# A change to a kernel

A Trainium2 kernel in raw Bass. Each change is traced through the code before it is run; then its result is given, and at the end why.

## The inputs

From the reference program:

~~~python
kernel_name = 'mk_gnn_preln_d1_gnn_r8_f63f50'
~~~

The reference program's inputs, by name, type and shape:

~~~text
x: float32 [12500, 64]
src: int32 [400000]
dst: int32 [400000]
edge_attr_3: float32 [400000, 3]
L0_gnn_W_node: float32 [3, 64, 64]
L0_gnn_W_e1: float32 [3, 3, 64]
L0_gnn_b_e1: float32 [3, 64]
L0_gnn_W_e2: float32 [3, 64, 64]
L0_gnn_b_e2: float32 [3, 64]
L0_gnn_Wa1: float32 [3, 131, 64]
L0_gnn_ba1: float32 [3, 64]
L0_gnn_Wa2: float32 [3, 64, 1]
L0_gnn_ba2: float32 [3, 1]
L0_gnn_bias: float32 [3, 64]
L0_gnn_ln_g: float32 [3, 64]
L0_gnn_ln_b: float32 [3, 64]
~~~

## The kernel

This version passes the check below. Parts that the changes do not touch are left out, as marked.

~~~python
from contextlib import ExitStack
import numpy as np
import concourse.bass as bass
from concourse import mybir
F32 = mybir.dt.float32
BF16 = mybir.dt.bfloat16
I32 = mybir.dt.int32
I16 = mybir.dt.int16
ALU = mybir.AluOpType
ACT = mybir.ActivationFunctionType
AX = mybir.AxisListType
P = 128
TILES = 5
EDGES = P * TILES
WIN = 32
WIN_BITS = 5
PARTS = 3
PICK = PARTS * WIN
TERMS = 6
SLOTS = 4
AHEAD = SLOTS - 1
GB = 7
LB = 2
# ... lines 24 to 28 left out
NUMBERS = 6
PREP = 12
BEYOND_STEPS = 9
def gnn_kernel(nc, x, src_t, dst_t, dst, eattr_t, w_node, w_node_t, w_e1, b_e1, w_e2, b_e2,
               wa1, ba1, wa2, ba2, bias, ln_g, ln_b, ident, ones, window_row, part_mask, ones_bf, first_node, out):
    N, C = x.shape
    L = w_node.shape[0]
    E = dst.shape[0]
    S = E // EDGES
    ROUNDS = S // SLOTS
    T = E // P
    BLOCKS = -(-N // P)
    GROUPS = BLOCKS // GB
    LGROUPS = BLOCKS // LB
    ROWS = LB * P
    LATEST = latest(S, N)
    LOOPED = len(looped(S, N))
    NPAD = BLOCKS * P
    FULL = N // P
    REST = N - FULL * P
# ... lines 49 to 51 left out
    SP_ROWS = S // 5
# ... lines 53 to 55 left out
    A = eattr_t.shape[0]
    MSG = TILES * 3 * C
    ATTR = TERMS * A
    K = PICK + ATTR + PARTS
    BOTTOM = slice(PICK, P)
    SPLIT = 625 if (A * E // P) % 625 == 0 else A * E // P // 15
    SPLITS = A * E // P // SPLIT
    assert SPLITS * SPLIT * P == A * E and 6 * SPLIT <= SLOTS * MSG and K <= P and PICK % 32 == 0
    ctx = ExitStack()
    with ctx:
        sb = lambda name, shape, dt=F32: ctx.enter_context(nc.sbuf_tensor(name, shape, dt))
        ps = lambda name, shape: ctx.enter_context(nc.psum_tensor(name, shape, F32))
        sem = lambda name: ctx.enter_context(nc.semaphore(name))
        dram = lambda name, shape, dt=F32: nc.dram_tensor(name, shape, dt, kind="Internal").ap()
        table = dram("gather_table", [2 * NPAD, 2 * C])
        ptable = dram("p_table", [L * NPAD, PARTS, C], BF16)
        attr_d = dram("attr_parts", [PARTS, A * E], BF16)
        rel_d = dram("dst_minus_base", [S, EDGES], I16)
        number_d = dram("supertile_numbers", [NUMBERS, S])
        acc = sb("acc", [P, max(NPAD, 8200 + T)])
        h = sb("h", [P, BLOCKS, C])
        src_all = sb("src_all", [P, T + AHEAD * TILES], I32)
# ... lines 78 to 84 left out
        idn = sb("idn", [P, P])
        iota_w = sb("iota_w", [P, WIN])
        pidx = sb("pidx", [P, 1])
        eps_c = sb("eps_c", [P, 1])
        wn = sb("wn", [C + 1, L, 3 * C])
        wnt = sb("wnt", [C, L, C])
        wab = sb("wab", [C, L, 2 * C])
        mask = sb("mask", [P, PARTS])
        wraw = sb("wraw", [P, L, 2 * C])
# ... lines 94 to 97 left out
        wo = sb("wo", [P, L, C])
        every = sb("every", [P, L, 4 * C + 3])
        ba2_all = sb("ba2_all", [P, L])
        cur = sb("cur", [P, 4 * C + 3])
        idx = sb("idx", [P, SLOTS, TILES], I32)
        msg_all = sb("msg_all", [P, SLOTS * TILES * 3 * C])
# ... lines 104 to 108 left out
        ain = msg_all[:, 0:2 * SPLIT].rearrange("p (u n) -> p u n", u=2)
# ... lines 110 to 119 left out
        hs = sb("hs", [P, 2, GB, C])
        hT = sb("hT", [C + 1, 2, GB * P])
        tabs = sb("tabs", [P, 2, GB, 3 * C])
        plow = sb("plow", [P, GB, C])
        pparts = sb("pparts", [P, 2, GB, PARTS, C], BF16)
        accs = sb("accs", [P, 2, ROWS])
        o1 = sb("o1", [P, GB, C])
        o2 = sb("o2", [P, GB, C])
        st = sb("st", [P, 4, GB])
        p1 = sb("p1", [P, 2, LB, C])
        p2 = sb("p2", [P, 2, LB, C])
        pst = sb("pst", [P, 2, 4, LB])
        zeros = sb("zeros", [P, ROWS])
        xg = sb("xg", [P, 2, LB, C])
        zr_ps = ps("zr_ps", [P, 4, 512])
# ... lines 135 to 140 stand in the diff
        s_base_w = sem("base_written")
        s_base_r = sem("base_read")
        s_prep = sem("dst_tables_ready")
# ... lines 144 to 150 stand in the diff
        s_zero = sem("acc_zeroed")
        s_hs = sem("h_staged")
        s_tr = sem("h_transposed")
        s_ht = sem("hT_ready")
        s_tab = sem("table_product_ready")
        s_tabs = sem("table_staged")
        s_pp = sem("p_split_step")
        s_ai = [sem(f"attributes_landed{u}") for u in range(2)]
        s_as_ = sem("attribute_split_step")
        s_ao = [sem(f"attribute_parts_written{u}") for u in range(2)]
        s_we = sem("edge_weights_step")
        s_wer = sem("edge_weights_laid_out")
        s_tw = [sem(f"table_written{u}") for u in range(2)]
        s_idx = sem("indices_laid_out")
        s_mark = sem("waits_passed")
        s_gat = [sem(f"gathered{k}") for k in range(SLOTS)]
        s_ld = [sem(f"edge_loads_landed{k}") for k in range(SLOTS)]
# ... lines 168 to 180 left out
        s_bs = sem("beyond_step")
        s_bi = sem("beyond_vector_step")
        s_as = sem("acc_staged")
        s_clear = sem("acc_group_cleared")
        s_up = sem("update_product_ready")
        s_ua = sem("update_step_a")
        s_var = sem("variance_ready")
        s_root = sem("root_ready")
        s_ub = sem("update_step_b")
# ... lines 190 to 193 left out
        s_lt = sem("new_tables_step")
        s_lw = [sem(f"new_tables_written{u}") for u in range(2)]
        s_xg = [sem(f"x_group_landed{u}") for u in range(2)]
        s_o = sem("output_group_ready")
        s_out = [sem(f"output_written{u}") for u in range(2)]
        s_blank = sem("odd_layers_table_blank")
        s_cur = sem(
"layer_constants_ready")
# ... lines 202 to 208 stand in the diff
            return l * S + s + (START + 1)
        def freed(l, s, ring):
            return l * S + s + (START + 1 - ring)
        def uses(l, i, k):
            return l * (ROUNDS + (k == 0)) + i
        def mark(eng):
            eng.sem_inc(s_mark, 1)
        def supertiles(eng, stages, nodes=()):
            last = S - 1 + max((lag for lag, _ in stages), default=0)
            def rounds(i, first):
                for k in range(SLOTS):
                    for lag, body in stages:
                        body(i + (k - lag) // SLOTS, i * SLOTS + (k - lag), (k - lag) % SLOTS)
# ... lines 222 to 230 left out
            per = STRIDE // SLOTS
            plain = min(LATEST * per, ROUNDS) if nodes else ROUNDS
            with eng.Fori(1, plain) as i:
                rounds(i, None)
            if nodes and LOOPED:
                with eng.Fori(LATEST, LATEST + LOOPED) as g:
                    for r in range(per):
                        rounds(g * per + r, (g, r))
            for n in range(ROUNDS * SLOTS, last + 1):
                for lag, body in stages:
                    if n - lag < S:
                        body((n - lag) // SLOTS, n - lag, (n - lag) % SLOTS)
            turns = sorted((STRIDE * (e // 2 * 2) + at + e % 2, e, order) for e in range(len(AFTER))
# ... lines 244 to 249 stand in the diff
            return l * LGROUPS + q + (1 - u)
        def composite(l):
            return upd_ps[0:C, l // 2, (l % 2) * 2 * C:(l % 2 + 1) * 2 * C]
        def update_bank(u):
            return (upd_ps, out_ps)[u][:, 0, :]
        def transpose_bank(u):
            return (upd_ps, out_ps)[u][0:C, 1, 0:ROWS]
        def acc_group(q):
            return acc[:, bass.ds(q * ROWS, ROWS)]
        def h_group(q):
            return h[:, bass.ds(q * LB, LB), :]
        def beyond(eng, l, body):
            mark(eng)
# ... lines 263 to 275 left out
        def tab_view():
            return zr_ps[:, :, :].rearrange("p b (u f) -> p (b u) f", u=2)
# ... lines 278 to 281 left out
        def dst_flat(): return acc[0:SP_ROWS, 0:5 * EDGES].bitcast(I32)
        def st_rel(): return acc[0:SP_ROWS, 3200:3200 + 5 * EDGES // 2].bitcast(I16)
        def number(r): return acc[0:SP_ROWS, 4800:4800 + NUMBERS * 5].rearrange("p (r n) -> p r n", n=5)[:, r, :]
        def numbers(): return acc[0:SP_ROWS, 4800:4800 + NUMBERS * 5].rearrange("p (r n) -> p r n", n=5)
        def st_base(): return acc[0:SP_ROWS, 4840:4845]
        def st_top(): return acc[0:SP_ROWS, 4845:4850]
        def st_first(): return acc[0:SP_ROWS, 4850:4855]
        def st_next(): return acc[0:SP_ROWS, 4855:4860]
        def off_all(): return acc[:, 5000:5000 + S]
        def number_row(r): return acc[0:1, 5640 + (r - 2) * S:5640 + (r - 1) * S]
        def dst_cols(): return acc[:, 8200:8200 + T].bitcast(I32)
        wa2_c, bias_c, g_c, b_c = (cur[:, n * C:(n + 1) * C] for n in range(4))
# ... lines 294 to 347 stand in the diff
                    sp.dma_start(ain[:, 1 - u, :], flat_in[:, bass.ds(c * SPLIT + SPLIT, SPLIT)]).then_inc(s_ai[1 - u], 16)
# ... lines 349 to 370 stand in the diff
                for u in range(2):
                    sp.wait_ge(s_lw[u], l * TURNS[u] * 32 + 16)
                sp.wait_ge(s_acc, done(l, -1))
                mark(sp)
                attr_rows = attr_d.rearrange("t (a e) -> (t a) e", a=A)
                def loads(s, k, p_row, landed):
                    sp.dma_start(rel[k][:, :], rel_d[bass.ds(s, 1), :].to_broadcast([PICK, EDGES])).then_inc(landed, 16)
                    sp.dma_start(right[0:PICK, k, 0:C], ptable[bass.ds(p_row, WIN)].rearrange("n t c -> (n t) c")).then_inc(landed, 16)
                    at = PICK
                    for parts in range(PARTS, 0, -1):
                        sp.dma_start(left[k][at:at + parts * A, :],
                                     attr_rows[0:parts * A, bass.ds(s * EDGES, EDGES)]).then_inc(landed, 16)
                        at += parts * A
                def window(s, v, c):
                    node = sp.value_load(start_i[0:1, bass.ds(s, 1)], min_val=0, max_val=N + WIN)
                    sp.wait_ge(s_bs, c * BEYOND_STEPS + 1)
                    row_ = nc.s_assert_within(node + v * WIN + l * NPAD, 0, L * NPAD - WIN)
# ... lines 388 to 391 left out
                def step(i, s, k):
                    base = sp.value_load(base_i[0:1, bass.ds(s, 1)], min_val=0, max_val=N - 1)
                    sp.wait_ge(s_zr, freed(l, s, SLOTS))
# ... lines 395 to 399 left out
        def _(pool):
            pool.memset(wraw[:, :, :], 0.0)
            pool.memset(wn[:, :, :], 0.0)
            pool.memset(h[:, FULL, :], 0.0).then_inc(s_const, 1)
            pool.memset(src_all[:, T:], 0)
# ... lines 405 to 407 left out
            pool.memset(eps_c[:, :], EPS)
            for l in range(L):
                pool.memset(every[:, l, 4 * C + 1:4 * C + 2], 0.0 if l < L - 1 else -3.0e38)
                pool.memset(every[:, l, 4 * C + 2:4 * C + 3], float(l % 2 * NPAD))
            pool.iota(iota_w[:, :], pattern=[[1, WIN]], base=0, channel_multiplier=0,
                      allow_small_or_imprecise_dtypes=True).then_inc(s_const, 1)
            for u in range(2):
# ... lines 415 to 421 stand in the diff
                pool.tensor_tensor(low, whole, out_parts(0), ALU.subtract).then_inc(chain, 1)
                pool.wait_ge(chain, n + 2)
                mark(pool)
                pool.tensor_copy(out_parts(1), low).then_inc(chain, 1)
                pool.wait_ge(chain, n + 3)
                pool.tensor_tensor(out_parts(2), low, out_parts(1), ALU.subtract).then_inc(chain, 1)
            def split_chunk(c, i, u):
                pool.wait_ge(s_ai[u], 16 * i + 16)
                pool.wait_ge(s_ao[u], 16 * i + 16)
                pool.wait_ge(s_as_, 4 * c + 1)
                mark(pool)
                split(lambda t: apart[:, u, t, :], ain[:, u, :], alow[:, :], s_as_, 4 * c + 1)
            with pool.Fori(0, SPLITS // 2) as c2:
                for u in range(2):
                    split_chunk(c2 * 2 + u, c2, u)
            split_chunk(SPLITS - 1, SPLITS // 2, 0)
# ... lines 438 to 452 stand in the diff
                for u in range(2):
                    pool.wait_ge(s_lw[u], l * TURNS[u] * 32 + 16)
                mark(pool)
                def gather(k, landed):
                    for j in range(TILES):
                        pool.indirect_dma_start(
                            out=msg[k][:, j, 0:2 * C], out_offset=None, in_=table,
                            in_offset=bass.IndirectOffsetOnAxis(ap=idx[:, k, j:j + 1], axis=0)).then_inc(landed, 16)
                def window(s, v, c):
                    pool.wait_ge(s_bs, c * BEYOND_STEPS + 2)
                    mark(pool)
# ... lines 464 to 466 left out
                def step(i, s, k):
                    pool.wait_ge(s_idx, l * COPIES + s + 1)
                    pool.wait_ge(s_sc, freed(l, s, SLOTS))
                    mark(pool)
                    gather(k, s_gat[k])
# ... lines 472 to 495 stand in the diff
                def index_rows(k, s):
                    return act.activation(idx[:, k, :], src_all[:, bass.ds(s * TILES, TILES)], ACT.Identity,
                                          bias=row_c)
                def window(s, v, c):
                    act.wait_ge(s_bs, c * BEYOND_STEPS + 1)
                    index_rows(0, s).then_inc(s_bs, 1)
                    act.wait_ge(s_bs, c * BEYOND_STEPS + 4)
                    act.activation(msg[0][:, :, 2 * C:3 * C], r_part(0), ACT.Relu).then_inc(s_bs, 1)
                    act.wait_ge(s_bs, c * BEYOND_STEPS + 6)
                    act.activation(a[:, 0, :], logit[:, 0, :], ACT.Sigmoid, bias=ba2_c).then_inc(s_bs, 1)
                beyond(act, l, window)
                act.wait_ge(s_bi, l + 1)
                def lay_out(i, s, k):
                    act.wait_ge(s_zsum, freed(l, s, SLOTS))
# ... lines 510 to 512 left out
                def take_r(i, s, k):
                    act.wait_ge(s_zr, done(l, s))
                    act.wait_ge(s_sc, freed(l, s, SLOTS))
                    act.activation(msg[k][:, :, 2 * C:3 * C], r_part(k % 2), ACT.Relu).then_inc(s_r, 1)
                def attention(i, s, k):
                    act.wait_ge(s_log, done(l, s))
                    act.wait_ge(s_ahot, freed(l, s, 2))
                    act.activation(a[:, k % 2, :], logit[:, k % 2, :], ACT.Sigmoid, bias=ba2_c).then_inc(s_a, 1)
# ... lines 521 to 523 left out
                def stage_acc(q, u, v, s):
                    act.wait_ge(s_acc, done(l, s))
                    act.wait_ge(s_up, group_freed(l, q, u))
                    act.copy(accs[:, u, :], acc_group(q)).then_inc(s_as, 1)
# ... lines 528 to 545 left out
                def take_hT(q, u, v, s):
                    with act.If(l < L - 1):
                        act.wait_ge(s_ltr, group_done(l, q))
                        act.wait_ge(s_ltp, group_freed(l, q, u))
                        act.copy(hT[0:C, u, 0:ROWS], transpose_bank(u)).then_inc(s_lht, 1)
                    act.nop()
                def store(q, u, v, s):
                    with act.If(l < L - 1):
                        rows = lambda t, row: t[bass.ds(row, ROWS)].rearrange("(b p) f -> p b f", p=P)
                        act.wait_ge(s_lt, (l * LGROUPS + q + 1) * TSTEPS + 1)
                        act.dma_start(rows(table, ((l + 1) & 1) * NPAD + q * ROWS), tabs[:, u, 0:LB, 0:2 * C]).then_inc(s_lw[u], 16)
                        act.dma_start(rows(ptable.rearrange("n t c -> n (t c)"),
                                           nc.s_assert_within(l * NPAD + (q * ROWS + NPAD), 0, L * NPAD - ROWS)),
                                      pparts[:, u, 0:LB, :, :].rearrange("p b t c -> p b (t c)")).then_inc(s_lw[u], 16)
                    act.nop()
                    with act.If(l > L - 2):
                        act.wait_ge(s_o, q + 2)
                        if isinstance(q, int) and q == LGROUPS - 1:
                            act.dma_start(out[FULL * P - P:FULL * P, :], tabs[:, u, 0, 0:C]).then_inc(s_out[u], 16)
                            act.dma_start(out[FULL * P:N, :], tabs[0:REST, u, 1, 0:C]).then_inc(s_out[u], 16)
                        else:
                            act.dma_start(out[bass.ds(q * ROWS, ROWS)].rearrange("(b p) c -> p b c", p=P),
                                          tabs[:, u, 0:LB, 0:C]).then_inc(s_out[u], 16)
# ... lines 569 to 572 left out
        def _(pe):
            pe.sem_inc(s_zr, START)
            pe.sem_inc(s_sc, START)
            pe.wait_ge(s_in, IN_DMAS * 16)
            for s_ in (s_up, s_ltr, s_ltp):
                pe.sem_inc(s_, 1)
            pe.wait_ge(s_w, W_DMAS)
            for l in range(L):
                t = pe.matmul(composite(l),
                              wnt[:, l, :], wab[:, l, :], start=True, stop=True)
# ... lines 583 to 602 stand in the diff
                pe.wait_ge(s_wer, l + 1)
                def zr_product(par, k):
                    for j in range(TILES):
                        t = pe.matmul(zr_tile(par, j), left[k][0:K, j * P:(j + 1) * P], right[0:K, k, :],
                                      start=True, stop=True)
                    return t
                def message_sum(par, k):
                    for j in range(TILES):
                        t = pe.matmul(out_ps[:, par, 0:WIN], msg[k][:, j, C:3 * C], ahot[:, par, j, :],
                                      start=(j == 0), stop=(j == TILES - 1))
                    return t
                def window(s, v, c):
                    pe.wait_ge(s_bs, c * BEYOND_STEPS + 3)
                    zr_product(0, 0).then_inc(s_bs, 1)
                    pe.wait_ge(s_bs, c * BEYOND_STEPS + 8)
                    message_sum(0, 0).then_inc(s_bs, 1)
# ... lines 619 to 637 left out
                def table_product(q, u, v, s):
                    with pe.If(l < L - 1):
                        pe.wait_ge(s_lhs, group_done(l, q))
                        mark(pe)
                        for j in range(LB):
                            t = pe.transpose(transpose_bank(u)[:, j * P:(j + 1) * P], hs[:, u, j, :], idn[:, :])
                        t.then_inc(s_ltr, 1)
                        pe.wait_ge(s_lht, group_done(l, q))
                        for j in range(LB):
                            at = LB * C + j * 3 * C
                            t = pe.matmul(update_bank(u)[:, at:at + 3 * C], hT[:, u, j * P:(j + 1) * P],
                                          wn[:, bass.ds(l, 1), :], start=True, stop=True)
                        t.then_inc(s_ltp, 1)
                    pe.nop()
                supertiles(pe, [(0, products), (2, sums)], [(3, update_product), (9, table_product)])
# ... lines 653 to 659 stand in the diff
            dve.tensor_tensor(number(4), st_top(), st_base(), ALU.subtract).then_inc(s_fl, 1)
            dve.tensor_tensor(number(5), st_base(), st_first(), ALU.is_lt).then_inc(s_fl, 1)
            dve.tensor_tensor(number(2), st_base(), st_first(), ALU.max).then_inc(s_fl, 1)
            dve.tensor_scalar(st_next(), st_base(), float(WIN), None, ALU.add).then_inc(s_fl, 1)
            dve.wait_ge(s_fl, 6)
            dve.scalar_tensor_tensor(number(0), number(5), -float(LATE), st_base(), ALU.mult, ALU.add).then_inc(s_fl, 1)
            dve.scalar_tensor_tensor(number(3), number(5), -float(WIN), st_next(), ALU.mult, ALU.add).then_inc(s_fl, 1)
            dve.tensor_scalar(number(1), number(5), float(LATE - WIN), float(WIN), ALU.mult, ALU.add).then_inc(s_fl, 1)
# ... lines 668 to 673 stand in the diff
            dve.tensor_tensor(low(wlow), low(wraw), low(wpart)[:, 0], ALU.subtract).then_inc(s_we, 1)
            dve.wait_ge(s_we, 2)
            dve.tensor_copy(low(wpart)[:, 1], low(wlow)).then_inc(s_we, 1)
            dve.wait_ge(s_we, 3)
            dve.tensor_tensor(low(wpart)[:, 2], low(wlow), low(wpart)[:, 1], ALU.subtract).then_inc(s_we, 1)
            dve.tensor_scalar(low(wsel)[:, 0], low(wpart)[:, 0], mask[BOTTOM, 0:1], None, ALU.mult).then_inc(s_we, 1)
            dve.wait_ge(s_we, 5)
            dve.scalar_tensor_tensor(low(wsel)[:, 1], low(wpart)[:, 1], mask[BOTTOM, 1:2], low(wsel)[:, 0],
                                     ALU.mult, ALU.add).then_inc(s_we, 1)
            dve.wait_ge(s_we, 6)
            dve.scalar_tensor_tensor(low(wrow), low(wpart)[:, 2], mask[BOTTOM, 2:3], low(wsel)[:, 1],
                                     ALU.mult, ALU.add).then_inc(s_we, 1)
            dve.wait_ge(s_we, 7)
            dve.tensor_copy(wo[0:C, :, :], idn[0:C, 0:C].unsqueeze(1).to_broadcast([C, L, C])).then_inc(s_prep, 1)
            dve.wait_ge(s_base_r, 48)
            dve.tensor_tensor(rel_all[:, :].rearrange("p (s j) -> p s j", j=TILES),
                              dst_cols().rearrange("p (s j) -> p s j", j=TILES),
                              off_all().unsqueeze(2).to_broadcast([P, S, TILES]), ALU.subtract).then_inc(s_prep, 1)
# ... lines 692 to 697 left out
            dve.tensor_copy(number_row(4), first_i[0:1, :]).then_inc(s_prep, 1)
            dve.wait_ge(s_prep, 7)
            dve.tensor_tensor(number_row(2), number_row(4), number_row(5), ALU.add).then_inc(s_prep, 1)
            dve.wait_ge(s_prep, 8)
            dve.tensor_copy(more_i[0:1, :], number_row(2)).then_inc(s_prep, 1)
            dve.tensor_tensor_scan(number_row(3), number_row(2), number_row(2), 0.0, ALU.add, ALU.bypass).then_inc(s_prep, 1)
# ... lines 704 to 710 stand in the diff
                dve.wait_ge(chain, n + 1)
                dve.scalar_tensor_tensor(mid, stats[:, 0, :].unsqueeze(2).to_broadcast([P, width, C]), -1.0 / C,
                                         raw, ALU.mult, ALU.add).then_inc(chain, 1)
                dve.wait_ge(chain, n + 2)
# ... lines 715 to 734 stand in the diff
                dve.sem_inc(s_lw[u], 16)
                dve.sem_inc(s_out[u], 16)
            dve.wait_ge(s_comp, 1)
            dve.tensor_copy(every[:, :, 4 * C:4 * C + 1], ba2_all[:, :].unsqueeze(2))
            for l in range(L):
                at = (l - 1) % L
# ... lines 741 to 752 stand in the diff
            with dve.Fori(0, L) as l:
                dve.wait_ge(s_ub, l * LGROUPS * BSTEPS + 1)
                dve.wait_ge(s_clear, l * LGROUPS + 1)
                dve.wait_ge(s_acc, done(l, -1))
                dve.tensor_copy(cur[:, :], every[:, bass.ds(l, 1), :]).then_inc(s_cur, 1)
                dve.tensor_copy(right[BOTTOM, :, :], wrow[BOTTOM, bass.ds(l, 1), :].to_broadcast([P - PICK, SLOTS, 2 * C])).then_inc(s_wer, 1)
                dve.wait_ge(s_cur, l + 1)
                def window(s, v, c):
                    node = dve.value_load(start_i[0:1, bass.ds(s, 1)], min_val=0, max_val=N + WIN)
                    at = c * BEYOND_STEPS + 1
                    dve.wait_ge(s_bs, at + 1)
# ... lines 764 to 775 left out
                    dve.tensor_tensor(hot[:, 0, :, :], iota_w[:, :].unsqueeze(1).to_broadcast([P, TILES, WIN]),
                                      drel[:, :].unsqueeze(2).to_broadcast([P, TILES, WIN]), ALU.is_equal).then_inc(s_bs, 1)
                    dve.wait_ge(s_bs, at + 4)
# ... lines 779 to 784 left out
                    dve.tensor_reduce(logit[:, 0, :], zw[:, :, :], axis=AX.X, op=ALU.add).then_inc(s_bs, 1)
# ... lines 786 to 824 left out
                def add(i, s, k):
# ... lines 826 to 829 left out
                    dve.tensor_tensor(win, win, out_ps[:, k % 2, 0:WIN], ALU.add).then_inc(s_acc, 1)
                gain = lambda t: t.unsqueeze(1).to_broadcast([P, LB, C])
                def centre(q, u, v, s):
                    dve.wait_ge(s_as, group_done(l, q))
                    dve.tensor_copy(acc_group(q), zeros[:, :]).then_inc(s_clear, 1)
                    dve.wait_ge(s_up, group_done(l, q))
                    dve.wait_ge(s_ub, (l * LGROUPS + q - u) * BSTEPS + 1)
                    n = (l * LGROUPS + q) * ASTEPS + 1
                    dve.wait_ge(s_ua, n)
                    dve.tensor_tensor(p1[:, u, :, :], update_bank(u)[:, 0:LB * C].rearrange("p (b c) -> p b c", c=C),
                                      gain(bias_c), ALU.add).then_inc(s_ua, 1)
                    dve.wait_ge(s_ua, n + 1)
                    squares(p1[:, u, :, :], p1[:, u, :, :], p2[:, u, :, :], pst[:, u, :, :], LB, s_ua, n + 1).then_inc(s_var, 1)
                def new_h(q, u, v, s):
                    n = (l * LGROUPS + q) * BSTEPS + 1
                    dve.wait_ge(s_root, group_done(l, q))
                    dve.reciprocal(pst[:, u, 3, :], pst[:, u, 2, :]).then_inc(s_ub, 1)
                    dve.wait_ge(s_ub, n + 1)
                    dve.tensor_tensor(p1[:, u, :, :], p2[:, u, :, :], pst[:, u, 3, :].unsqueeze(2).to_broadcast([P, LB, C]),
                                      ALU.mult).then_inc(s_ub, 1)
                    dve.wait_ge(s_ub, n + 2)
                    dve.tensor_tensor(p2[:, u, :, :], p1[:, u, :, :], gain(g_c), ALU.mult).then_inc(s_ub, 1)
                    dve.wait_ge(s_ub, n + 3)
                    dve.tensor_tensor(p1[:, u, :, :], p2[:, u, :, :], gain(b_c), ALU.add).then_inc(s_ub, 1)
                    dve.wait_ge(s_ub, n + 4)
                    dve.scalar_tensor_tensor(h_group(q), p1[:, u, :, :], floor_c, h_group(q), ALU.max, ALU.add).then_inc(s_ub, 1)
                def results(q, u, v, s):
                    with dve.If(l < L - 1):
                        n = (l * LGROUPS + q) * TSTEPS + 1
# ... lines 859 to 876 stand in the diff
                        dve.wait_ge(s_lw[u], (L - 1) * TURNS[u] * 32 + 16)
                        dve.wait_ge(s_out[u], v * 16 + 16)
                        dve.wait_ge(s_xg[u], v * 16 + (32 if isinstance(q, int) and q == LGROUPS - 1 else 16))
                        dve.tensor_tensor(tabs[:, u, 0:LB, 0:C], h_group(q), xg[:, u, :, :], ALU.add).then_inc(s_o, 1)
                    dve.nop()
                supertiles(dve, [(0, window_pick), (1, z_sum), (1, edge_hot), (1, z_weighted), (2, hot_times_a),
                                 (1, logits), (3, add)], [(4, centre), (6, new_h), (10, results)])
def latest(supertiles, nodes):
    behind = 1
    while any(supertiles * (q + 1) * LB * P / nodes + SLACK > STRIDE * (q + behind)
# ... lines 887 to 893 left out
def first_node(supertiles, nodes):
# ... lines 895 to 898 left out
def part_mask(attrs):
    part = [j for j in range(PARTS) for _ in range((PARTS - j) * attrs)] + list(range(PARTS))
# ... lines 901 to 903 left out
def laid_out(inputs):
    keep = np.ascontiguousarray
    src, dst = np.asarray(inputs["src"]), np.asarray(inputs["dst"])
# ... lines 907 to 934 left out
~~~

## The check

Each version is built for the chip and then run in the instruction-level simulator with its race detector on. The run must end, and the outputs must be finite and agree with the reference within bounds. A version can fail by a data race, a semaphore race, a deadlock, NaN or inf, wrong values, a read of memory that it has not written, or a refusal by the build. The simulator fills memory that was never written with NaN and refuses most reads of bytes that still belong to an earlier tile.

## Change 1, to the kernel above

~~~diff
--- before.py
+++ after.py
@@ -135,6 +135,7 @@
         out_ps = ps("out_ps", [P, 2, 512])
         upd_ps = ps("upd_ps", [P, 2, 512])
         s_in = sem("inputs_landed")
+        s_dst = sem("flat_dst_landed")
         s_x = sem("x_landed")
         s_const = sem("constants_made")
         s_fl = sem("flat_dst_step")
@@ -144,7 +145,6 @@
         s_ln0 = sem("first_ln_step")
         s_ln0v = sem("first_variance_ready")
         s_ln0r = sem("first_root_ready")
-        s_h = sem("h_ready")
         s_w = sem("weights_landed")
         s_comp = sem("composite_product_ready")
         s_wn = sem("composite_weights_ready")
@@ -202,7 +202,7 @@
         block = ctx.enter_context(nc.Block())
         W_DMAS = 16 * (9 + 3 * L)
         LOADS = 16 * (2 + PARTS)
-        IN_DMAS = 7 + SLOTS + 2 + 2 * TERMS + PARTS
+        IN_DMAS = 5 + SLOTS + 2 + 2 * TERMS + PARTS
         ASTEPS, BSTEPS, TSTEPS = 4, 5, 5
         LSTEPS = 5
         def done(l, s):
@@ -244,6 +244,23 @@
                            for order, (at, _) in enumerate(nodes))
             for _, e, order in turns:
                 nodes[order][1](AFTER[e], e % 2, e // 2 + (LOOPED if e % 2 == 0 else 0), S - 1)
+        def first_groups(eng, *stages):
+            last = GROUPS - 1 + max(lag for lag, _ in stages)
+            peel = -(-max(lag for lag, _ in stages) // 2) * 2
+            for n in range(peel):
+                for lag, body in stages:
+                    if n >= lag:
+                        body(n - lag, (n - lag) // 2, (n - lag) % 2)
+            with eng.Fori(peel // 2, GROUPS // 2) as q2:
+                for u in range(2):
+                    for lag, body in stages:
+                        body(q2 * 2 + (u - lag), q2 + (u - lag) // 2, (u - lag) % 2)
+            for n in range(GROUPS, last + 1):
+                for lag, body in stages:
+                    if n - lag < GROUPS:
+                        body(n - lag, (n - lag) // 2, (n - lag) % 2)
+        def first_transpose_bank(u):
+            return (upd_ps, out_ps)[u]
         def group_done(l, q):
             return l * LGROUPS + q + 2
         def group_freed(l, q, u):
@@ -294,54 +311,20 @@
         ba2_c, floor_c, row_c = (cur[:, 4 * C + n:4 * C + n + 1] for n in range(3))
         @block.sync
         def _(sp):
-            sp.dma_start(src_all[:, 0:T], src_t).then_inc(s_in, 16)
+            flat_in = eattr_t.rearrange("a e -> (a e)").rearrange("(p n) -> p n", p=P)
+            flat_out = attr_d.rearrange("t (p n) -> p t n", p=P)
+            sp.dma_start(dst_flat(), dst.rearrange("(p n) -> p n", p=SP_ROWS)).then_inc(s_dst, 16)
+            sp.dma_start(st_first(), first_node.rearrange("(p n) -> p n", p=SP_ROWS)).then_inc(s_dst, 16)
+            sp.dma_start(ain[:, 0, :], flat_in[:, 0:SPLIT]).then_inc(s_ai[0], 16)
+            sp.wait_ge(s_const, 1)
+            sp.dma_start(h[:, 0:FULL, :], x[0:FULL * P, :].rearrange("(b p) c -> p b c", p=P)).then_inc(s_x, 16)
+            sp.dma_start(h[0:REST, FULL, :], x[FULL * P:N, :]).then_inc(s_x, 16)
             sp.dma_start(dst_cols(), dst_t).then_inc(s_in, 16)
-            sp.dma_start(st_first(), first_node.rearrange("(p n) -> p n", p=SP_ROWS)).then_inc(s_in, 16)
-            sp.dma_start(acc[0:SP_ROWS, 0:5 * EDGES].bitcast(I32), dst.rearrange("(p n) -> p n", p=SP_ROWS)).then_inc(s_in, 16)
-            sp.dma_start(idn[:, :], ident).then_inc(s_in, 16)
-            sp.dma_start(hT[C:C + 1, 0, :], ones[0:1, 0:GB * P]).then_inc(s_in, 16)
-            sp.dma_start(hT[C:C + 1, 1, :], ones[0:1, 0:GB * P]).then_inc(s_in, 16)
             for k in range(SLOTS):
                 sp.dma_start(left[k][PICK + ATTR:K, :], ones_bf[0:PARTS, :]).then_inc(s_in, 16)
             sp.dma_start(pidx[:, :], window_row).then_inc(s_in, 16)
-            sp.dma_start(mask[:, :], part_mask).then_inc(s_in, 16)
-            sp.wait_ge(s_const, 1)
-            for t in range(TERMS):
-                rows = slice(PICK + t * A, PICK + (t + 1) * A)
-                sp.dma_start(wraw[rows, :, 0:C], wa1[:, 2 * C:2 * C + A, :].rearrange("l a c -> a l c")).then_inc(s_in, 16)
-                sp.dma_start(wraw[rows, :, C:2 * C], w_e1.rearrange("l a c -> a l c")).then_inc(s_in, 16)
-            for t in range(PARTS):
-                row_ = PICK + ATTR + t
-                sp.dma_start(wraw[row_:row_ + 1, :, C:2 * C], b_e1.rearrange("(o l) c -> o l c", o=1)).then_inc(s_in, 16)
-            sp.dma_start(h[:, 0:FULL, :], x[0:FULL * P, :].rearrange("(b p) c -> p b c", p=P)).then_inc(s_x, 16)
-            sp.dma_start(h[0:REST, FULL, :], x[FULL * P:N, :]).then_inc(s_x, 16)
-            sp.wait_ge(s_fl, 10)
-            sp.dma_start(number_d.rearrange("r (p n) -> p r n", p=SP_ROWS), numbers()).then_inc(s_base_w, 16)
-            sp.dma_start(rel_d.rearrange("(p a) n -> p (a n)", p=SP_ROWS), st_rel()).then_inc(s_base_w, 16)
-            sp.wait_ge(s_base_w, 32)
-            sp.dma_start(off_all(), number_d[0].partition_broadcast(P)).then_inc(s_base_r, 16)
-            sp.dma_start(start_off[:, :], number_d[1].partition_broadcast(P)).then_inc(s_base_r, 16)
-            sp.dma_start(acc[0:1, 5640:5640 + (NUMBERS - 2) * S], number_d[2:NUMBERS].rearrange("r n -> (r n)").unsqueeze(0)).then_inc(s_base_r, 16)
-            for dst_ap, src_ap in [
-                    (wnt[:, :, :], w_node_t.rearrange("l a b -> a l b")),
-                    (wab[:, :, C:2 * C], wa1[:, 0:C].rearrange("l a b -> a l b")),
-                    (wab[:, :, 0:C], wa1[:, C:2 * C].rearrange("l a b -> a l b")),
-                    (wo[C:2 * C, :, :], w_e2.rearrange("l a b -> a l b")),
-                    (every[:, :, 0:C], wa2.rearrange("l c a -> a l c").to_broadcast([P, L, C])),
-                    (every[:, :, C:2 * C], bias.unsqueeze(0).to_broadcast([P, L, C])),
-                    (every[:, :, 2 * C:3 * C], ln_g.unsqueeze(0).to_broadcast([P, L, C])),
-                    (every[:, :, 3 * C:4 * C], ln_b.unsqueeze(0).to_broadcast([P, L, C])),
-                    (ba2_all[:, :], ba2.rearrange("l a -> a l").to_broadcast([P, L]))]:
-                sp.dma_start(dst_ap, src_ap).then_inc(s_w, 16)
-            for l in range(L):
-                at = (l - 1) % L
-                sp.dma_start(wn[0:C, at, C:2 * C], w_node[l]).then_inc(s_w, 16)
-                sp.dma_start(wn[C:C + 1, at, 0:C], ba1[l:l + 1]).then_inc(s_w, 16)
-                sp.dma_start(wn[C:C + 1, at, C:2 * C], b_e2[l:l + 1]).then_inc(s_w, 16)
-            flat_in = eattr_t.rearrange("a e -> (a e)").rearrange("(p n) -> p n", p=P)
-            flat_out = attr_d.rearrange("t (p n) -> p t n", p=P)
+            sp.dma_start(src_all[:, 0:T], src_t).then_inc(s_in, 16)
             def split_io(c, u, last):
-                cols = lambda t, c_: t[..., bass.ds(c_ * SPLIT, SPLIT)]
                 if not last:
                     sp.wait_ge(s_as_, 4 * c + 1)
                     mark(sp)
@@ -349,22 +332,12 @@
                 sp.wait_ge(s_as_, 4 * c + 5)
                 mark(sp)
                 sp.dma_start(flat_out[:, :, bass.ds(c * SPLIT, SPLIT)], apart[:, u, :, :]).then_inc(s_ao[u], 16)
-            sp.dma_start(ain[:, 0, :], flat_in[:, 0:SPLIT]).then_inc(s_ai[0], 16)
             with sp.Fori(0, SPLITS // 2) as c2:
                 for u in range(2):
                     split_io(c2 * 2 + u, u, False)
             split_io(SPLITS - 1, 0, True)
             for u in range(2):
                 sp.wait_ge(s_ao[u], 16 * ((SPLITS + 1 - u) // 2) + 16)
-            with sp.Fori(0, GROUPS // 2) as q2:
-                for u in range(2):
-                    q = q2 * 2 + u
-                    sp.wait_ge(s_tabs, q + 2)
-                    rows = lambda t: t[bass.ds(q * (GB * P), GB * P)].rearrange("(b p) f -> p b f", p=P)
-                    sp.dma_start(rows(table), tabs[:, u, :, 0:2 * C]).then_inc(s_tw[u], 16)
-                    sp.wait_ge(s_pp, q * 4 + 5)
-                    sp.dma_start(rows(ptable.rearrange("n t c -> n (t c)")),
-                                 pparts[:, u, :, :, :].rearrange("p b t c -> p b (t c)")).then_inc(s_tw[u], 16)
             for u in range(2):
                 sp.wait_ge(s_tw[u], GROUPS * 16 + 32)
             with sp.Fori(0, L) as l:
@@ -415,7 +388,6 @@
                 pool.sem_inc(s_ao[u], 16)
                 pool.sem_inc(s_tw[u], 32)
             pool.sem_inc(s_as_, 1)
-            pool.sem_inc(s_pp, 1)
             def split(out_parts, whole, low, chain, n):
                 pool.tensor_copy(out_parts(0), whole).then_inc(chain, 1)
                 pool.wait_ge(chain, n + 1)
@@ -438,15 +410,9 @@
             pool.wait_ge(s_prep, PREP)
             mark(pool)
             pool.memset(acc[:, :], 0.0).then_inc(s_zero, 1)
-            with pool.Fori(0, GROUPS // 2) as q2:
-                for u in range(2):
-                    q = q2 * 2 + u
-                    pool.wait_ge(s_tabs, q + 2)
-                    pool.wait_ge(s_tw[u], q2 * 32 + 32)
-                    pool.wait_ge(s_pp, q * 4 + 1)
-                    mark(pool)
-                    split(lambda t: pparts[:, u, :, t, :], tabs[:, u, :, 2 * C:3 * C], plow[:, :, :], s_pp, q * 4 + 1)
             pool.wait_ge(s_blank, 16)
+            for u in range(2):
+                pool.wait_ge(s_ao[u], 16 * ((SPLITS + 1 - u) // 2) + 16)
             for u in range(2):
                 pool.wait_ge(s_tw[u], GROUPS * 16 + 32)
             with pool.Fori(0, L) as l:
@@ -472,24 +438,70 @@
                 supertiles(pool, [(0, step)])
         @block.scalar
         def _(act):
+            act.dma_start(mask[:, :], part_mask).then_inc(s_in, 16)
+            act.dma_start(idn[:, :], ident).then_inc(s_in, 16)
+            act.dma_start(hT[C:C + 1, 0, :], ones[0:1, 0:GB * P]).then_inc(s_in, 16)
+            act.dma_start(hT[C:C + 1, 1, :], ones[0:1, 0:GB * P]).then_inc(s_in, 16)
+            act.wait_ge(s_const, 1)
+            for t in range(TERMS):
+                rows = slice(PICK + t * A, PICK + (t + 1) * A)
+                act.dma_start(wraw[rows, :, 0:C], wa1[:, 2 * C:2 * C + A, :].rearrange("l a c -> a l c")).then_inc(s_in, 16)
+                act.dma_start(wraw[rows, :, C:2 * C], w_e1.rearrange("l a c -> a l c")).then_inc(s_in, 16)
+            for t in range(PARTS):
+                row_ = PICK + ATTR + t
+                act.dma_start(wraw[row_:row_ + 1, :, C:2 * C], b_e1.rearrange("(o l) c -> o l c", o=1)).then_inc(s_in, 16)
+            act.wait_ge(s_fl, 10)
+            act.dma_start(number_d.rearrange("r (p n) -> p r n", p=SP_ROWS), numbers()).then_inc(s_base_w, 16)
+            act.dma_start(rel_d.rearrange("(p a) n -> p (a n)", p=SP_ROWS), st_rel()).then_inc(s_base_w, 16)
+            for dst_ap, src_ap in [
+                    (wnt[:, :, :], w_node_t.rearrange("l a b -> a l b")),
+                    (wab[:, :, C:2 * C], wa1[:, 0:C].rearrange("l a b -> a l b")),
+                    (wab[:, :, 0:C], wa1[:, C:2 * C].rearrange("l a b -> a l b")),
+                    (wo[C:2 * C, :, :], w_e2.rearrange("l a b -> a l b")),
+                    (every[:, :, 0:C], wa2.rearrange("l c a -> a l c").to_broadcast([P, L, C])),
+                    (every[:, :, C:2 * C], bias.unsqueeze(0).to_broadcast([P, L, C])),
+                    (every[:, :, 2 * C:3 * C], ln_g.unsqueeze(0).to_broadcast([P, L, C])),
+                    (every[:, :, 3 * C:4 * C], ln_b.unsqueeze(0).to_broadcast([P, L, C])),
+                    (ba2_all[:, :], ba2.rearrange("l a -> a l").to_broadcast([P, L]))]:
+                act.dma_start(dst_ap, src_ap).then_inc(s_w, 16)
+            for l in range(L):
+                at = (l - 1) % L
+                act.dma_start(wn[0:C, at, C:2 * C], w_node[l]).then_inc(s_w, 16)
+                act.dma_start(wn[C:C + 1, at, 0:C], ba1[l:l + 1]).then_inc(s_w, 16)
+                act.dma_start(wn[C:C + 1, at, C:2 * C], b_e2[l:l + 1]).then_inc(s_w, 16)
+            act.wait_ge(s_base_w, 32)
+            act.dma_start(off_all(), number_d[0].partition_broadcast(P)).then_inc(s_base_r, 16)
+            act.dma_start(start_off[:, :], number_d[1].partition_broadcast(P)).then_inc(s_base_r, 16)
+            act.dma_start(acc[0:1, 5640:5640 + (NUMBERS - 2) * S], number_d[2:NUMBERS].rearrange("r n -> (r n)").unsqueeze(0)).then_inc(s_base_r, 16)
             act.wait_ge(s_const, 2)
             act.dma_start(table[NPAD:2 * NPAD].rearrange("(b p) f -> p b f", p=P),
                           zeros[:, 0:2 * C].unsqueeze(1).to_broadcast([P, BLOCKS, 2 * C])).then_inc(s_blank, 16)
-            with act.Fori(0, GROUPS) as q:
-                act.wait_ge(s_ln0v, q + 1)
-                act.activation(st[:, 2, :], st[:, 1, :], ACT.Sqrt, bias=eps_c[:, :], scale=1.0 / C).then_inc(s_ln0r, 1)
+            act.sem_inc(s_tabs, 1)
             act.sem_inc(s_r, START)
             act.sem_inc(s_a, START)
             for s_ in (s_as, s_root, s_lhs, s_lht):
                 act.sem_inc(s_, 1)
-            act.wait_ge(s_h, 1)
-            with act.Fori(0, GROUPS // 2) as q2:
-                for u in range(2):
-                    q = q2 * 2 + u
-                    act.copy(hs[:, u, :, :], h[:, bass.ds(q * GB, GB), :]).then_inc(s_hs, 1)
-                    act.wait_ge(s_tr, q + 1)
-                    act.copy(hT[0:C, u, 0:512], out_ps[0:C, 0, :])
-                    act.copy(hT[0:C, u, 512:GB * P], out_ps[0:C, 1, 0:GB * P - 512]).then_inc(s_ht, 1)
+            def first_hT(q, i, u):
+                act.wait_ge(s_tr, q + 1)
+                act.copy(hT[0:C, u, 0:512], first_transpose_bank(u)[0:C, 0, :])
+                act.copy(hT[0:C, u, 512:GB * P], first_transpose_bank(u)[0:C, 1, 0:GB * P - 512]).then_inc(s_ht, 1)
+            def first_root(q, i, u):
+                act.wait_ge(s_ln0v, q + 1)
+                act.activation(st[:, 2, :], st[:, 1, :], ACT.Sqrt, bias=eps_c[:, :], scale=1.0 / C).then_inc(s_ln0r, 1)
+            def first_stage(q, i, u):
+                act.wait_ge(s_ln0, (q + 1) * LSTEPS + 1)
+                act.copy(hs[:, u, :, :], h[:, bass.ds(q * GB, GB), :]).then_inc(s_hs, 1)
+            def first_rows(q, i, u):
+                act.wait_ge(s_tab, q + 1)
+                act.wait_ge(s_tw[u], i * 32 + 32)
+                act.copy(tabs[:, u, :, :], tab_view()[:, 0:GB, 0:3 * C]).then_inc(s_tabs, 1)
+            def first_store(q, i, u):
+                rows = lambda t: t[bass.ds(q * (GB * P), GB * P)].rearrange("(b p) f -> p b f", p=P)
+                act.wait_ge(s_pp, q * 4 + 5)
+                act.dma_start(rows(table), tabs[:, u, :, 0:2 * C]).then_inc(s_tw[u], 16)
+                act.dma_start(rows(ptable.rearrange("n t c -> n (t c)")),
+                              pparts[:, u, :, :, :].rearrange("p b t c -> p b (t c)")).then_inc(s_tw[u], 16)
+            first_groups(act, (1, first_hT), (0, first_root), (0, first_stage), (3, first_store), (2, first_rows))
             with act.Fori(0, L) as l:
                 act.wait_ge(s_acc, done(l, -1))
                 act.wait_ge(s_cur, l + 1)
@@ -583,20 +595,20 @@
             t.then_inc(s_comp, 1)
             pe.wait_ge(s_wn, 1)
             mark(pe)
-            with pe.Fori(0, GROUPS // 2) as q2:
-                for u in range(2):
-                    q = q2 * 2 + u
-                    pe.wait_ge(s_hs, q + 1)
-                    mark(pe)
-                    for j in range(GB):
-                        t = pe.transpose(out_ps[0:C, j // 4, (j % 4) * P:(j % 4 + 1) * P], hs[:, u, j, :], idn[:, :])
-                    t.then_inc(s_tr, 1)
-                    pe.wait_ge(s_ht, q + 1)
-                    pe.wait_ge(s_tabs, q + 1)
-                    for j in range(GB):
-                        t = pe.matmul(tab_view()[:, j, 0:3 * C], hT[:, u, j * P:(j + 1) * P], wn[:, L - 1, :],
-                                      start=True, stop=True)
-                    t.then_inc(s_tab, 1)
+            def first_transposes(q, i, u):
+                pe.wait_ge(s_hs, q + 1)
+                mark(pe)
+                for j in range(GB):
+                    t = pe.transpose(first_transpose_bank(u)[0:C, j // 4, (j % 4) * P:(j % 4 + 1) * P], hs[:, u, j, :], idn[:, :])
+                t.then_inc(s_tr, 1)
+            def first_product(q, i, u):
+                pe.wait_ge(s_ht, q + 1)
+                pe.wait_ge(s_tabs, q + 1)
+                for j in range(GB):
+                    t = pe.matmul(tab_view()[:, j, 0:3 * C], hT[:, u, j * P:(j + 1) * P], wn[:, L - 1, :],
+                                  start=True, stop=True)
+                t.then_inc(s_tab, 1)
+            first_groups(pe, (0, first_transposes), (1, first_product))
             pe.wait_ge(s_tabs, GROUPS + 1)
             with pe.Fori(0, L) as l:
                 pe.wait_ge(s_acc, done(l, -1))
@@ -653,7 +665,7 @@
         @block.vector
         def _(dve):
             f3 = dst_flat().rearrange("p (a n) -> p a n", n=EDGES)
-            dve.wait_ge(s_in, IN_DMAS * 16)
+            dve.wait_ge(s_dst, 32)
             dve.tensor_reduce(st_base(), f3, axis=AX.X, op=ALU.min).then_inc(s_fl, 1)
             dve.tensor_reduce(st_top(), f3, axis=AX.X, op=ALU.max).then_inc(s_fl, 1)
             dve.wait_ge(s_fl, 2)
@@ -668,6 +680,7 @@
             dve.wait_ge(s_fl, 9)
             dve.tensor_tensor(st_rel().rearrange("p (a n) -> p a n", n=EDGES), f3,
                               number(0).unsqueeze(2).to_broadcast([SP_ROWS, 5, EDGES]), ALU.subtract).then_inc(s_fl, 1)
+            dve.wait_ge(s_in, IN_DMAS * 16)
             low = lambda t: t[BOTTOM]
             dve.tensor_copy(low(wpart)[:, 0], low(wraw)).then_inc(s_we, 1)
             dve.wait_ge(s_we, 1)
@@ -704,7 +717,6 @@
             dve.wait_ge(s_prep, 10)
             dve.tensor_copy(total_i[0:1, :], number_row(3)[:, S - 1:S]).then_inc(s_prep, 1)
             dve.tensor_tensor(first_i[0:1, :], number_row(3), number_row(2), ALU.subtract).then_inc(s_prep, 1)
-            dve.wait_ge(s_x, 32)
             dve.wait_ge(s_const, 2)
             def squares(raw, sq, mid, stats, width, chain, n):
                 dve.tensor_reduce(stats[:, 0, :], raw, axis=AX.X, op=ALU.add).then_inc(chain, 1)
@@ -715,20 +727,8 @@
                 dve.tensor_tensor(sq, mid, mid, ALU.mult).then_inc(chain, 1)
                 dve.wait_ge(chain, n + 3)
                 return dve.tensor_reduce(stats[:, 1, :], sq, axis=AX.X, op=ALU.add)
-            for s_ in (s_ln0, s_tabs, s_bs, s_ua, s_ub, s_lt, s_clear, s_o):
+            for s_ in (s_ln0, s_pp, s_bs, s_ua, s_ub, s_lt, s_clear, s_o):
                 dve.sem_inc(s_, 1)
-            with dve.Fori(0, GROUPS) as q:
-                n = q * LSTEPS + 1
-                dve.wait_ge(s_ln0, n)
-                squares(h[:, bass.ds(q * GB, GB), :], o1[:, :, :], o2[:, :, :], st, GB, s_ln0, n).then_inc(s_ln0v, 1)
-                dve.wait_ge(s_ln0r, q + 1)
-                dve.reciprocal(st[:, 3, :], st[:, 2, :]).then_inc(s_ln0, 1)
-                dve.wait_ge(s_ln0, n + 4)
-                dve.scalar_tensor_tensor(h[:, bass.ds(q * GB, GB), :], o2[:, :, :], 0.0,
-                                         st[:, 3, :].unsqueeze(2).to_broadcast([P, GB, C]),
-                                         ALU.max, ALU.mult).then_inc(s_ln0, 1)
-            dve.wait_ge(s_ln0, GROUPS * LSTEPS + 1)
-            dve.sem_inc(s_h, 1)
             for s_ in (s_pick, s_zsum, s_zw, s_log, s_hot, s_ahot, s_acc):
                 dve.sem_inc(s_, START)
             for u in range(2):
@@ -741,12 +741,33 @@
                 dve.tensor_copy(wn[0:C, at, 0:C], composite(l)[:, 0:C])
                 dve.tensor_copy(wn[0:C, at, 2 * C:3 * C], composite(l)[:, C:2 * C])
             dve.drain().then_inc(s_wn, 1)
-            with dve.Fori(0, GROUPS // 2) as q2:
-                for u in range(2):
-                    q = q2 * 2 + u
-                    dve.wait_ge(s_tab, q + 1)
-                    dve.wait_ge(s_tw[u], q2 * 32 + 32)
-                    dve.tensor_copy(tabs[:, u, :, :], tab_view()[:, 0:GB, 0:3 * C]).then_inc(s_tabs, 1)
+            def first_centre(q, i, u):
+                n = q * LSTEPS + 1
+                dve.wait_ge(s_ln0, n)
+                squares(h[:, bass.ds(q * GB, GB), :], o1[:, :, :], o2[:, :, :], st, GB, s_ln0, n).then_inc(s_ln0v, 1)
+            def first_h(q, i, u):
+                n = q * LSTEPS + 1
+                dve.wait_ge(s_ln0r, q + 1)
+                dve.reciprocal(st[:, 3, :], st[:, 2, :]).then_inc(s_ln0, 1)
+                dve.wait_ge(s_ln0, n + 4)
+                dve.scalar_tensor_tensor(h[:, bass.ds(q * GB, GB), :], o2[:, :, :], 0.0,
+                                         st[:, 3, :].unsqueeze(2).to_broadcast([P, GB, C]),
+                                         ALU.max, ALU.mult).then_inc(s_ln0, 1)
+            def p_parts(part, whole, low, chain, n):
+                dve.wait_ge(chain, n)
+                dve.tensor_copy(part(0), whole).then_inc(chain, 1)
+                dve.wait_ge(chain, n + 1)
+                dve.tensor_tensor(low, whole, part(0), ALU.subtract).then_inc(chain, 1)
+                dve.wait_ge(chain, n + 2)
+                dve.tensor_copy(part(1), low).then_inc(chain, 1)
+                dve.wait_ge(chain, n + 3)
+                dve.tensor_tensor(part(2), low, part(1), ALU.subtract).then_inc(chain, 1)
+            def first_parts(q, i, u):
+                dve.wait_ge(s_tabs, q + 2)
+                p_parts(lambda t: pparts[:, u, :, t, :], tabs[:, u, :, 2 * C:3 * C], plow[:, :, :], s_pp, q * 4 + 1)
+            dve.wait_ge(s_x, 32)
+            first_groups(dve, (0, first_centre), (3, first_parts), (0, first_h))
+            dve.wait_ge(s_ln0, GROUPS * LSTEPS + 1)
             for u in range(2):
                 dve.wait_ge(s_tw[u], GROUPS * 16 + 32)
             dve.wait_ge(s_zero, 1)
@@ -859,18 +880,10 @@
                         dve.wait_ge(s_ltp, group_done(l, q))
                         dve.wait_ge(s_lw[u], (l * TURNS[u] + v) * 32 + 16)
                         dve.wait_ge(s_lt, n)
-                        part = lambda t: pparts[:, u, 0:LB, t, :]
                         dve.tensor_copy(tabs[:, u, 0:LB, :],
                                         update_bank(u)[:, LB * C:LB * 4 * C].rearrange("p (b f) -> p b f", b=LB)).then_inc(s_lt, 1)
-                        dve.wait_ge(s_lt, n + 1)
-                        whole = tabs[:, u, 0:LB, 2 * C:3 * C]
-                        dve.tensor_copy(part(0), whole).then_inc(s_lt, 1)
-                        dve.wait_ge(s_lt, n + 2)
-                        dve.tensor_tensor(plow[:, 0:LB, :], whole, part(0), ALU.subtract).then_inc(s_lt, 1)
-                        dve.wait_ge(s_lt, n + 3)
-                        dve.tensor_copy(part(1), plow[:, 0:LB, :]).then_inc(s_lt, 1)
-                        dve.wait_ge(s_lt, n + 4)
-                        dve.tensor_tensor(part(2), plow[:, 0:LB, :], part(1), ALU.subtract).then_inc(s_lt, 1)
+                        p_parts(lambda t: pparts[:, u, 0:LB, t, :], tabs[:, u, 0:LB, 2 * C:3 * C], plow[:, 0:LB, :],
+                                s_lt, n + 1)
                     dve.nop()
                     with dve.If(l > L - 2):
                         dve.wait_ge(s_ub, (l * LGROUPS + q + 1) * BSTEPS + 1)
~~~

### Trace

1. Hunks in order.
   - Semaphores: `s_dst` is added and `s_h` removed. `IN_DMAS` changes 7 to 5.
   - `first_groups` and `first_transpose_bank` are new.
   - SP: `dst_flat`, `st_first`, `ain[:, 0]` and x load first. Weight, number and first-table DMAs leave.
   - Pool: the `s_pp` start and table split go; an `s_ao` wait is added.
   - ACT: it takes over those DMAs (store among them) and the `tabs` copy; its own hT, root and stage work becomes stages.
   - PE: `first_transposes` alternates `upd_ps`/`out_ps`; `first_product` lags by one.
   - DVE: waits `s_dst` first and `s_in` later. First LN, `first_parts` and `p_parts` are interleaved; `results` uses `p_parts`.

2. Does `s_in` still reach its count? SP issues `dst_cols`, SLOTS `left` rows, `pidx` and `src_all`: 3 + 4 = 7. ACT issues mask, idn and two hT rows (4), then 12 `wraw` DMAs and 3 bias rows. The total is 26; `5 + 4 + 2 + 12 + 3` = 26. `s_dst` gets two DMAs and its wait is 32. `s_w` gets 9 + 3L DMAs as before. All counts agree with full totals, the only value the Trainium skill's DMA page accepts as proof that data landed.

3. Is anything used on DVE before its load? The `s_fl` steps printed read `dst_flat()` and `st_first()`, both under `s_dst`. The `low(wraw)` copy, `idn`, `dst_cols` and `mask` come after `dve.wait_ge(s_in, IN_DMAS * 16)`. h is first read after `dve.wait_ge(s_x, 32)`. The DMA to `dst_cols` lands at acc columns from 8200, clear of `dst_flat` (0 to 3200). Closed.

4. Prep cycle? ACT stops at `s_fl` 10, which needs only DVE and `s_dst`. All ACT contributions to `s_in` precede that wait, so DVE's later `s_in` wait is met. ACT then waits `s_base_w` 32 on its own two DMAs, and issues `s_base_r`. PE needs `s_in`, `s_w`; DVE needs `s_comp`; PE needs `s_wn`. No ring.

5. `first_groups` indices. ACT's largest lag is 3, so peel = 4: n = 0..3 by hand, then q2 from 2. At q2 = 2, u = 0, lag 3: group 1, i = 2 + (-3)//2 = 0, slot 1. At u = 1, lag 2: group 3, i = 1, slot 1. Both match q//2 and q%2. The tail covers n = GROUPS to GROUPS + 2, with `n - lag < GROUPS`. PE peels 2, DVE 4. Each body runs once per group, in order.

6. Does the pipeline lock? At trip n ACT runs hT(n-1), root(n), stage(n), store(n-3), rows(n-2).
   - DVE runs centre(n), parts(n-3), h(n); parts(n-3) needs `s_tabs` n-1, given by rows(n-3) at ACT trip n-1.
   - PE runs transposes(n), product(n-1); product(n-2), needed by rows(n-2), runs at PE trip n-1 after hT(n-2), which ACT also did at trip n-1.
   - First trips: centre(0) meets `s_ln0` 1, root(0), h(0) brings `s_ln0` to 6, stage(0) waits 6. At n = 1 hT(0) waits `s_tr` 1. At n = 2 rows(0) waits `s_tab` 1 and `s_tw[0]` 32 (Pool's start), and brings `s_tabs` to 2. At n = 3 parts(0) waits 2 and takes `s_pp` from 1 to 5; store(0) waits 5.
   - Middle, n = 6: rows(4) wants `s_tw[0]` 2*32+32 = 96: 32 plus stores 0 and 2, the latter issued at n = 5.
   - Last: the stores up to store(GROUPS-1) bring each `s_tw` to GROUPS*16+32, as waited for.
   No dependence points forward.

7. Buffer reuse on overlap.
   - Could DVE parts(q) overwrite `pparts[:, u]` while store(q-2) reads it? It waits `s_tabs` q+2, given by rows(q), which waited for both DMAs of store(q-2).
   - `tabs[:, u]`: rows(q) follows store(q-2) on ACT, whose `s_pp` wait shows that parts(q-2) was done, and the `s_tw` wait covers the DMA.
   - `hs[:, u]`: stage(q) follows hT(q-1), which waited `s_tr` q.
   - `hT[0:C, u]`: hT(q) at trip q+1 follows rows(q-2), which waited `s_tab` q-1.
   - `st` and `o2`: centre(q+1) waits for all of h(q) through `s_ln0`. `plow`: `p_parts` opens with `wait_ge(chain, n)`.

8. PSUM. Transposes(q) into bank pair u follows product(q-2), which waited `s_ht` q-1, so ACT's read of that pair is finished. ACT reads pair u; PE's next transposes write the other tensor. `upd_ps` also holds `composite`: `dve.drain().then_inc(s_wn, 1)` follows DVE's reads and PE waits `s_wn`. `zr_ps`: product(q) waits `s_tabs` q+1, meaning that rows(q-1) is done. The Trainium skill's PSUM page makes two engines in one bank an error; each pair here is separated.

9. The Pool split is gone, so what orders gathers into `msg` (aliasing `ain`, `msg_all`) after the attribute write-out? The old SP stores raised `s_tw` after SP's `s_ao` waits. That link is cut, but Pool now waits `s_ao[u]` itself with SP's final value. ACT's writes into `msg` follow PE products, which depend on SP loads after SP's `s_ao` waits. This holds.

10. `ain[:, 0, :]` is loaded at once now. Printed users of `msg_all` before the layers are the split's views; lines 104 to 108 and 110 to 119, with the other views, are left out. The size assert, 6*SPLIT, fits ain (2), alow (1) and bf16 apart (3). Nothing printed writes there earlier.

11. Does SP still see the DRAM and index data in the layers? `rel_d` was finished before ACT passed `s_base_w`; SP's `s_tw` wait follows ACT's stores. DVE's prep results precede its `s_pp` increments on a strict FIFO queue, per the skill's PSUM page. The `table` blank covers rows from NPAD, first stores rows below NPAD. `s_h` has no printed user left.

12. `results`: the copy takes `s_lt` n to n+1, `p_parts` begins at n+1 and adds four; TSTEPS is 5 and `store` waits the next multiple plus one. Operands are legal: ACT and DVE read PSUM, Pool none.

13. The riskiest new access is DVE's write of `pparts[:, u]` with no `s_tw` wait of its own. It is closed by `act.wait_ge(s_tw[u], i * 32 + 32)` in `first_rows` through `s_tabs`. Residual doubt lies in omitted aliases and omitted uses of `s_h`. The forecast is a pass.

Verdict before the run: it passes the check (chance of passing: 86 in 100).

### Result

The version passed the check.

## Why change 1 passed

A near version failed with a data race:

~~~text
RaceCondition: Single-core race (core 0)
WRITE(msg_all) without proper synchronization with prior op READ(msg_all) that updates attribute_parts_written0 to 144, but this WRITE only waited on attribute_parts_written0 >= 128. Both are SDMA packets (numbered per (queue, engine) ring, over the whole run, in the order their producers registered them): prior is packets on HWDGE queue of SP (qSPDynamicHW) engines 0,1,2,3,4,5,6,7,8,9,10,11,12,13,14,15 (#40 on engine 0); current is packets on SWDGE queue 0 (qPoolDynamic) engines 0,1,2,3,4,5,6,7,8,9,10,11,12,13,14,15 (#10 on engine 0): different DMA queues, and nothing but a waited semaphore o [cut]
[cut]
~~~

From that version to this one:

~~~diff
--- before.py
+++ after.py
@@ -412,4 +412,6 @@
             pool.memset(acc[:, :], 0.0).then_inc(s_zero, 1)
             pool.wait_ge(s_blank, 16)
+            for u in range(2):
+                pool.wait_ge(s_ao[u], 16 * ((SPLITS + 1 - u) // 2) + 16)
             for u in range(2):
                 pool.wait_ge(s_tw[u], GROUPS * 16 + 32)
~~~

The likeliest break is Pool's gathers into `msg[k]` over storage from which SP still stores the attribute parts. `ain` is printed as a view of `msg_all`. The definitions of `apart` and `msg` are left out, but the message names `msg_all` for both sides.

Before the change SP issued the first-table stores after its own `s_ao` waits, so Pool's `s_tw` wait also implied that the part stores had landed. Now `first_store` on ACT raises `s_tw`, and no ACT line printed waits on `s_ao`. That implication is gone. Pool's own last `split_chunk` waits only `16 * i + 16` with i = `SPLITS // 2`.

The added `pool.wait_ge(s_ao[u], 16 * ((SPLITS + 1 - u) // 2) + 16)` restores the order. The near version lacks only these two lines. Its message says slot 0 reaches 144 while the write waited for 128: the final value 144 fits SPLITS = 15, where the last chunk's wait is 16 * 7 + 16 = 128, one store of 16 short. The writer is a Pool SWDGE packet, likely a gather.

The rule is from the Trainium skill's DMA page: for DMAs on different queues, as here, only a waited full completion count orders them. The message says the same.

On a chip. No chip run of this version is shown, and a pass in the simulator leaves that open.

The trace in hindsight. The forecast was right. Step 9 decided it: it saw that "That link is cut" and that Pool now waits on `s_ao[u]` with SP's final value, 144 for slot 0 and 128 for slot 1 if SPLITS is 15.

The recount agrees: 26 input DMAs, peel 4, `s_tw[0]` 96 before rows(4), `s_ln0` 6 and `s_pp` 5 after group 0.

Step 13 ranked the `pparts` write as riskiest, while the near run shows the gather was the exposed access. Steps 9 and 10 rested partly on left-out lines: PE's `products` and the SP window loads, and the sizes of `alow` and `apart`. The pass settles, for the simulator, the doubts about omitted aliases and omitted uses of `s_h`.

To carry over. When a store moves to another engine's queue, list the earlier waits of the old issuer that its semaphore also stood for, and check that each consumer reusing that memory still waits for the full final DMA count, itself or through work that follows another engine's wait for it.
